# A change to a kernel

A Trainium2 kernel in raw Bass. Each change is traced through the code before it is run; then its result is given, and at the end why.

## The inputs

From the reference program:

~~~python
kernel_name = 'mk_prb_d2_jaxref_r8_c2f5c0'
~~~

The reference program's inputs, by name, type and shape:

~~~text
L0_attn_x: float32 [4, 512, 256]
L0_attn_wq: float32 [256, 256]
L0_attn_bq: float32 [256]
L0_attn_wk: float32 [256, 256]
L0_attn_bk: float32 [256]
L0_attn_wv: float32 [256, 256]
L0_attn_bv: float32 [256]
L0_attn_wo: float32 [256, 256]
L0_attn_bo: float32 [256]
L0_ffn_router_weight: float32 [32, 256]
L0_ffn_e_bias: float32 [32]
L0_ffn_Wg: float32 [32, 176, 256]
L0_ffn_Wu: float32 [32, 176, 256]
L0_ffn_Wd: float32 [32, 256, 176]
L0_ffn_sWg: float32 [352, 256]
L0_ffn_sWu: float32 [352, 256]
L0_ffn_sWd: float32 [256, 352]
L1_attn_Wq: float32 [16, 256]
L1_attn_Wk: float32 [16, 256]
L1_attn_Wog: float32 [256, 256]
L1_attn_Wig: float32 [256, 256]
L1_attn_g_weight: float32 [256]
L1_ffn_gate_weight: float32 [8, 256]
L1_ffn_gate_w: float32 [8, 176, 256]
L1_ffn_up_w: float32 [8, 176, 256]
L1_ffn_down_w: float32 [8, 256, 176]
L1_ffn_sh_gate_w: float32 [352, 256]
L1_ffn_sh_up_w: float32 [352, 256]
L1_ffn_sh_down_w: float32 [256, 352]
~~~

## The kernel

This version passes the check below. Parts that the changes do not touch are left out, as marked.

~~~python
from contextlib import ExitStack
import numpy as np
import concourse.bass as bass
from concourse import mybir
F32 = mybir.dt.float32
I32 = mybir.dt.int32
U32 = mybir.dt.uint32
ALU = mybir.AluOpType
ACT = mybir.ActivationFunctionType
AX_X = mybir.AxisListType.X
P = 128
D = 256
KD = D // P
BATCH, SEQ = 4, 512
T = BATCH * SEQ
BLK = 512
NBLK = T // BLK
NT = T // P
# ... lines 19 to 104 left out
EXPERTS1_AT, TABLE1_AT, DECAY_AT = 0, 1, 3
# ... lines 106 to 117 left out
def build(nc, x_nat, w_attn, sh_gu0, sh_dn0, wgu0, wdn0, vecs, rows, consts, blank1, wgu1, wdn1, sh_gu1, sh_dn1, w_kq,
          w_og, out):
    with ExitStack() as ctx:
        def sem(name):
            return ctx.enter_context(nc.semaphore(name))
        banks = ctx.enter_context(nc.psum_tensor("banks", [P, 8, BLK], F32))
        bank = [banks[:, i, :] for i in range(8)]
# ... lines 125 to 235 left out
        qf = sums("qf", [P, BATCH, 2, BLK])
# ... lines 237 to 241 left out
        kq = dense1("kq", [P, KD, 2, BATCH, P])
# ... lines 243 to 263 left out
        q_bd = late("q_bd", [P, NCH, BATCH, CH])
        k_bd = late("k_bd", [P, NCH, BATCH, CH])
        e_bd = late("e_bd", [P, NCH, BATCH, CH])
# ... lines 267 to 321 left out
        placed = sem("placed")
# ... lines 323 to 325 left out
        slot_mm = sem("slot_mm")
# ... lines 327 to 335 left out
        sh_turned = sem("sh_turned")
# ... lines 337 to 391 left out
        chain = sem("chain")
# ... lines 393 to 420 left out
        def _(sp):
# ... lines 422 to 490 left out
            sp.wait_ge(placed, 1)
            experts_in(1)
            for b in range(BATCH):
                if b == BATCH - 2:
# ... lines 495 to 500 left out
                if b == BATCH - 2:
                    for g in range(AHEAD):
                        block_rows(g)
            sp.wait_ge(acc_st, 16 * BATCH)
# ... lines 505 to 553 left out
        def _(pool):
# ... lines 555 to 591 left out
            pool.wait_ge(placed, 1)
# ... lines 593 to 609 left out
            pool.wait_ge(acc_st, 16 * BATCH)
# ... lines 611 to 619 left out
            pool.wait_ge(summed, 1)
            v.memset(q_bd[:], 0.0)
            v.memset(k_bd[:], 0.0)
            v.memset(e_bd[:], 0.0).then_inc(bd_clear, 1)
            v.memset(s_st[:, 0, :], 0.0).then_inc(state_clear, 1)
            pool.wait_ge(ids_made, 5)
            pool.wait_ge(xg_blank[1], 16 * BLANK_STORES[1])
            pool.wait_ge(nat_normed, 2 * NBLK)
            pool.wait_ge(w_done, 3)
            pool.wait_ge(placed, 2)
            for k in range(TOPK1):
                for t in range(NT):
                    scatter_rows(1, t, k, scattered)
            for g in range(NB0, ALL_BLOCKS):
                add_rows(g)
        @block.tensor
        def _(pe):
            eye = cst[:, C_ID:C_ID + P]
            def to_width(c, k):
                pe.wait_ge(nat_normed, c + 1)
                if c % NBLK:
                    pe.wait_ge(normed, 2 * c + k - 1)
                for j in range(4):
                    mm = pe.transpose(width_bank(k)[:, j * P:(j + 1) * P],
                                      tok[:, 4 * (c % NBLK) + j, k * P:(k + 1) * P], eye)
                mm.then_inc(width_tp, 1)
            def gates(c):
                n = c // NBLK
                w, many = (shw1, GATES1) if n else (shw0, GATES0)
                pe.wait_ge(normed, 2 * c + 2)
                pe.wait_ge(shared_in[n], 32 if n else 16)
                for t in range(4 * c, 4 * c + 4):
                    if t % NT >= len(GATE_BANKS):
                        pe.wait_ge(sh_silu, t - len(GATE_BANKS) + 1)
                    for k in range(KD):
                        mm = pe.matmul(gate_bank(t)[:, 0:many], xn[:, k, t % NT * P:(t % NT + 1) * P],
                                       w[:, k, 0:many], start=k == 0, stop=k == 1)
                    mm.then_inc(sh_gate_mm, 1)
            def slot_sums(n):
                pe.wait_ge(upto_done, n + 1)
                pe.wait_ge(const_made, 2)
                if n:
                    pe.wait_ge(kq_act, 1)
                experts, u, m = (E1, upto1, mask1) if n else (E0, upto, mask)
                rank_ = bank[7][:, 0:NT * experts]
                pe.matmul(rank_, ones[:], u[:].rearrange("p e t -> p t e"),
                          start=True, stop=False, skip_group_check=True)
                pe.matmul(rank_, cst[:, C_NEGL:C_NEGL + P], m[:].rearrange("p e t -> p t e"),
                          start=False, stop=True, skip_group_check=True)
                pe.matmul(bank[6][:, D:D + experts], ones[:], u[:, :, NT - 1],
                          start=True, stop=True, skip_group_check=True).then_inc(slot_mm, 1)
            def expert_row(n):
                pe.wait_ge(expert_done, n + 1)
                if n:
                    pe.wait_ge(sh_added, TABLE1_AT)
                    mm = pe.matmul(bank[6][0:1, D:D + COLS1], e_col1[:], cst[:, C_ID:C_ID + COLS1],
                                   start=True, stop=True, skip_group_check=True)
                else:
                    for j, cols in enumerate((P, COLS0 - P)):
                        mm = pe.matmul(bank[6][0:1, D + j * P:D + j * P + cols], e_col[:, j, :],
                                       cst[:, C_ID:C_ID + cols], start=True, stop=True, skip_group_check=True)
                mm.then_inc(table_mm, 1)
            def shared_up(t):
                if t == NT:
                    pe.wait_ge(sh_silu, 2 * NT)
                if t >= NT + 2:
                    pe.wait_ge(sh_hid, t - 1)
                for k in range(KD):
                    mm = pe.matmul(bank[2 * (t % 2) + 1][:, 0:SHARED], xn[:, k, t % NT * P:(t % NT + 1) * P],
                                   shw1[:, k, GATES1:SHARED1_W], start=k == 0, stop=k == 1)
                mm.then_inc(sh_up_mm, 1)
            def shared_turn(t):
                pe.wait_ge(sh_hid, t + 1)
                pe.wait_ge(sh_turned, t)
                for c, at in enumerate((0, P, SHARED - P)):
                    mm = pe.transpose(bank[4][:, c * P:(c + 1) * P], silu_of(t)[:, at:at + P], eye)
                mm.then_inc(sh_tp, 1)
            def shared_down(t):
                pe.wait_ge(sh_turned, t + 1)
                if t >= NT + 2:
# ... lines 700 to 715 stand in the diff
            def query_product(b, m):
                if b >= 2:
                    pe.wait_ge(q_biased, 2 * (b - 2) + m + 1)
                else:
                    pe.wait_ge(sh_silu, 2 * len(GATE_BANKS) + 2 * b + m + 1)
                for k in range(KD):
                    mm = pe.matmul(bank[2 * (b % 2) + m][:], w0[:, k, m * P:(m + 1) * P], xn[:, k, blk(b)],
                                   start=k == 0, stop=k == 1)
                mm.then_inc(q_mm, 1)
            pe.wait_ge(const_in, 16)
            for c in range(NBLK):
                to_width(c, 0)
                to_width(c, 1)
                if c >= 1:
                    gates(c - 1)
            gates(NBLK - 1)
            pe.wait_ge(weights0_in, 32)
            for b in range(BATCH):
                query_product(b, 0)
                if b == BATCH - 1:
                    slot_sums(0)
                query_product(b, 1)
            def kv_product(t):
                b, j = divmod(t, 4)
                if t >= 2:
                    pe.wait_ge(kv_biased, t - 1)
                else:
                    pe.wait_ge(q_biased, 2 * (BATCH - 2) + t + 1)
                for k in range(KD):
                    mm = pe.matmul(bank[j % 2][:], xn[:, k, t * P:(t + 1) * P], w0[:, k, D:3 * D],
                                   start=k == 0, stop=k == 1)
                mm.then_inc(kv_mm, 1)
            def up_product(t):
                if t >= 1:
                    pe.wait_ge(sh_hid, t)
                else:
                    pe.wait_ge(q_biased, 2 * BATCH)
                for k in range(KD):
                    mm = pe.matmul(bank[3][:, 0:SHARED], xn[:, k, t * P:(t + 1) * P],
                                   shw0[:, k, GATES0:SHARED0_W], start=k == 0, stop=k == 1)
                mm.then_inc(sh_up_mm, 1)
            def hidden_turn(t):
                b, j = divmod(t, 4)
                pe.wait_ge(sh_hid, t + 1)
                if b == BATCH - 1:
                    pe.wait_ge(kv_biased, NT)
                    pe.wait_ge(sh_turned, t - 1)
                elif j < 2:
                    pe.wait_ge(attn_turned, 2 * b + j + 1)
                else:
                    pe.wait_ge(sh_turned, t)
                for c, at in enumerate((0, P, SHARED - P)):
                    mm = pe.transpose(turn_bank(t)[:, c * P:(c + 1) * P], gates0[:, t, at:at + P], eye)
                mm.then_inc(sh_tp, 1)
            def state_product(b, hb):
                pe.wait_ge(kv_full, b + 1)
                if b >= 1:
                    pe.wait_ge(state_masked, 2 * b)
                for j in range(4):
                    mm = pe.matmul(bank[4][:, hb * KVW:hb * KVW + P + 1], kv[:, b % 2, j, hb, 0:P],
                                   kv[:, b % 2, j, 2 + hb, 0:P + 1], start=j == 0, stop=j == 3,
                                   skip_group_check=True)
                mm.then_inc(state_mm, 1)
            def ratio_product(t):
                b, j = divmod(t, 4)
                pe.wait_ge(state_masked, 2 * b + 2)
                pe.wait_ge(q_full, b + 1)
                if t >= 1:
                    pe.wait_ge(attn_nat, t)
                for hb in range(2):
                    mm = pe.matmul(bank[5][:, hb * SW:(hb + 1) * SW], qf[:, b, hb, j * P:(j + 1) * P],
                                   state[:, hb, :], start=True, stop=True, skip_group_check=True)
                mm.then_inc(ratio_mm, 1)
            def attn_turn(b, k):
                pe.wait_ge(attn_nat, 4 * b + 4)
                if b == 0 and k == 0:
                    pe.wait_ge(table_done, 1)
                elif b == BATCH - 1 and k == 1:
                    pe.wait_ge(attn_turned, 2 * b + 1)
                else:
# ... lines 796 to 799 left out
            def out_product(t):
                result = out_bank(t)[:, 0:D]
                pe.wait_ge(sh_turned, t + 1)
                if t == 1:
                    pe.wait_ge(placed, 1)
                if t >= 2:
                    pe.wait_ge(attn_added, t - 1)
                for c in range(SC):
                    pe.matmul(result, sh_t[:, t % 2, c, :], shd0[:, c, :], start=c == 0, stop=False,
                              skip_group_check=True)
                b, j = divmod(t, 4)
                pe.wait_ge(attn_turned, 2 * b + 2)
                for k in range(KD):
                    mm = pe.matmul(result, at_[:, k, j * P:(j + 1) * P], w0[:, k, 3 * D:4 * D],
                                   start=False, stop=k == 1, skip_group_check=True)
                mm.then_inc(projected, 1)
            for b in range(BATCH + 2):
                now, before, last = b < BATCH, 1 <= b <= BATCH, b >= 2
# ... lines 818 to 881 left out
                if k == 1:
                    mm.then_inc(x_tp, 1)
            def block_up(g, k):
                if k == 0:
                    pe.wait_ge(xt_done, g + 1)
                    if g == 0:
                        pe.wait_ge(attn_added, NT - 1)
                    if g >= 2:
                        pe.wait_ge(hid_done, g - 1)
                    if g == 0:
                        pe.wait_ge(w_in[0], 16)
                    if g in loaded:
                        pe.wait_ge(weights_ready, loaded[g])
                    if g == ALL_READY_AT:
                        for c, (low, high) in enumerate(W_CHUNKS):
                            pe.wait_ge(w_in[c], 16 * (high - low) if c == 2 else 16)
                        for c in range(len(D_CHUNKS)):
                            pe.wait_ge(wd_in[c], 16)
                    if g == NB0:
                        pe.wait_ge(gu1_in, 32)
                w = gu1 if g >= NB0 else wgu
                mm = pe.matmul(bank[2 + g % 2][:, 0:2 * F0], xt[:, g % 2, k, :],
                               w[:, bass.ds(expert[g], 1), k, :].rearrange("p a n -> p (a n)"),
                               start=k == 0, stop=k == 1, skip_group_check=True)
                if k == 1:
                    mm.then_inc(gu_mm, 1)
            def block_hidden_turn(g, c):
                if c == 0:
                    pe.wait_ge(hid_done, g + 1)
                    if g >= 1:
                        pe.wait_ge(ht_done, g)
                mm = pe.transpose(bank[6][0:FH, c * P:(c + 1) * P], hb_[:, g % 2, c * FH:(c + 1) * FH], eye)
                if c == 1:
                    mm.then_inc(ht_tp, 1)
            def block_down(g, c):
                if c == 0:
                    pe.wait_ge(ht_done, g + 1)
                    if g == 0:
                        pe.wait_ge(attn_added, NT)
                    if g == 0:
                        pe.wait_ge(wd_in[0], 16)
                    if g >= 1:
                        pe.wait_ge(y_done, g)
                w = (dn1 if g >= NB0 else wd)[:, bass.ds(expert[g], 1), c, :].rearrange("p a n -> p (a n)")
                mm = pe.matmul(bank[7][:, 0:D], ht[:, g % 2, c, :], w, start=c == 0, stop=c == 1,
                               skip_group_check=True)
                if c == 1:
                    mm.then_inc(d_mm, 1)
            def blocks_begin(low):
                for g in (low, low + 1):
                    expert_of(g)
                    block_turn(g, 0)
                    block_turn(g, 1)
                block_up(low, 0)
                block_up(low, 1)
            def block_front(g, low, high):
                if g + 2 < high:
                    expert_of(g + 2)
                if g + 1 < high:
                    block_up(g + 1, 0)
                if g + 2 < high:
                    block_turn(g + 2, 0)
                if g + 1 < high:
                    block_up(g + 1, 1)
                if g + 2 < high:
                    block_turn(g + 2, 1)
            def block_back(g, low, high):
                for c in range(2):
                    if low <= g - 1 < high:
                        block_down(g - 1, c)
                    if g < high:
                        block_hidden_turn(g, c)
            pe.wait_ge(table_done, 2)
            blocks_begin(0)
            for g in range(NB0 + 1):
                block_front(g, 0, NB0)
                block_back(g, 0, NB0)
            def recurrence_product(w):
                if w == 0:
                    pe.wait_ge(normed, 4 * NBLK)
# ... lines 962 to 971 stand in the diff
                    to_width(NBLK + c, k)
                if c >= 1:
# ... lines 974 to 981 stand in the diff
            def chunk_scores(c):
                if c == 0:
                    pe.wait_ge(gla_ready, 1)
                    pe.wait_ge(sh_hid, 2 * NT)
                    pe.wait_ge(sh_added, NT)
                else:
                    pe.wait_ge(ke_done, c)
                    pe.wait_ge(s_done, c)
                if c >= 2:
                    pe.wait_ge(go_silu, c - 1)
                pe.transpose(bank[5][:, D:D + P], flat(e_bd, c), eye)
                pe.matmul(bank[0][:, 0:P], flat(k_bd, c), flat(q_bd, c), start=True, stop=True,
                          skip_group_check=True).then_inc(sc_mm, 1)
            def chunk_output(c):
                pe.wait_ge(ke_done, c + 1)
                pe.wait_ge(sc_done, c + 1)
                if c >= 1:
                    pe.wait_ge(s_done, c)
                    pe.wait_ge(o_done, c)
                    pe.wait_ge(o_turned, c)
                else:
                    pe.wait_ge(state_clear, 1)
                pe.matmul(bank[0][:, D:2 * D], ke[:, c % 2, :], tok[:, c, :], start=True, stop=True,
                          skip_group_check=True).then_inc(upd_mm, 1)
                pe.matmul(bank[1][:, 0:D], sc[:, c % 2, :], tok[:, c, :], start=True, stop=False,
                          skip_group_check=True)
                pe.matmul(bank[1][:, 0:D], flat(q_bd, c), s_st[:, c % 2, :], start=False, stop=True,
                          skip_group_check=True).then_inc(o_mm, 1)
            def chunk_turn(c):
                pe.wait_ge(o_done, c + 1)
                if c >= 1:
                    pe.wait_ge(o_turned, c)
                for k in range(KD):
                    mm = pe.transpose(bank[1][:, D + k * P:D + (k + 1) * P], o_nat[:, c % 2, k * P:(k + 1) * P], eye)
                mm.then_inc(o_tp, 1)
            def chunk_gate(c):
                if c >= 1:
                    pe.wait_ge(go_silu, c)
                else:
                    pe.wait_ge(og_in, 16)
                pe.wait_ge(ke_done, min(c + 2, NCH))
                for k in range(KD):
                    pe.matmul(bank[5][:, 0:D], xn[:, k, c * P:(c + 1) * P], og[:, k, D:2 * D],
                              start=k == 0, stop=False, skip_group_check=True)
                pe.wait_ge(o_turned, c + 1)
                for k in range(KD):
                    mm = pe.matmul(bank[5][:, 0:D], o_t[:, c % 2, k, :], og[:, k, 0:D],
                                   start=False, stop=k == 1, skip_group_check=True)
                mm.then_inc(go_mm, 1)
            def recur(n):
                c, odd = divmod(n - GLA_AT, 2)
                if odd:
                    if 0 <= c < NCH:
                        chunk_output(c)
                    if 0 <= c - 1 < NCH:
                        chunk_gate(c - 1)
                else:
                    if 0 <= c < NCH:
                        chunk_scores(c)
                    if 0 <= c - 1 < NCH:
                        chunk_turn(c - 1)
            for n in range(GLA_AT, GLA_AT + LEAD):
                recur(n)
            blocks_begin(NB0)
            for n in range(STEPS1):
                block_front(NB0 + n, NB0, ALL_BLOCKS)
                if n >= GLA_AT:
                    recur(n + LEAD)
                block_back(NB0 + n, NB0, ALL_BLOCKS)
        @block.scalar
        def _(act):
            v = nc.scalar
            eps = cst[:, C_EPS:C_EPS + 1]
            def norm_std(c):
                tiles = slice(4 * (c % NBLK), 4 * (c % NBLK) + 4)
                act.wait_ge(var_done, c + 1)
                v.activation(rstd[:, tiles], mean_var[:, tiles, 1], ACT.Sqrt, bias=eps).then_inc(std_done, 1)
            def norm_apply(c):
                act.wait_ge(rstd_done, c + 1)
                at = 4 * (c % NBLK)
# ... lines 1062 to 1106 left out
            for b in range(BATCH):
# ... lines 1108 to 1122 left out
            for b in range(BATCH + 2):
# ... lines 1124 to 1129 left out
                if b < BATCH:
# ... lines 1131 to 1242 left out
        def _(dve):
# ... lines 1244 to 1321 left out
            def place(n):
# ... lines 1323 to 1342 left out
                v.tensor_scalar(ints[:], tops[:, :, 0:k], -1.0, None, ALU.add).then_inc(placed, 1)
# ... lines 1344 to 1387 left out
            def expert_table(n):
                dve.wait_ge(table_mm, n + 1)
                cols = COLS1 if n else COLS0
                v.tensor_copy((table1 if n else table)[0:1, 0:cols], bank[6][0:1, D:D + cols]).then_inc(table_done, 1)
# ... lines 1392 to 1406 left out
            def shared_hidden(t):
                dve.wait_ge(sh_silu, t + 1)
                dve.wait_ge(sh_up_mm, t + 1)
                up = bank[3 if t < NT else 2 * (t % 2) + 1][:, 0:SHARED]
                v.tensor_tensor(silu_of(t), silu_of(t), up, ALU.mult).then_inc(sh_hid, 1)
            def shared_add(t):
                dve.wait_ge(sh_dn_mm, t - NT + 1)
                x = acc[:, t % NT, :]
                v.tensor_tensor(x, bank[5 + t % 2][:, 0:D], x, ALU.add).then_inc(sh_added, 1)
# ... lines 1416 to 1483 left out
            for b in range(BATCH + 2):
                now, before, last = b < BATCH, 1 <= b <= BATCH, b >= 2
                if now:
                    kv_bias(4 * b)
                    shared_hidden(4 * b)
# ... lines 1489 to 1498 left out
                if now:
                    shared_hidden(4 * b + 1)
# ... lines 1501 to 1509 left out
                if now:
                    shared_hidden(4 * b + 2)
# ... lines 1512 to 1518 left out
                if now:
                    shared_hidden(4 * b + 3)
# ... lines 1521 to 1530 left out
                if b == 1:
                    expert_table(0)
# ... lines 1533 to 1580 left out
            for c in range(NBLK):
                if c + 1 < NBLK:
                    sum_up(c + 1)
                norm_scale(NBLK + c)
                if c + 1 < NBLK:
                    norm_stats(NBLK + c + 1)
            v.memset(tot1[:], 0.0).then_inc(summed, 1)
            def group_order(gr):
                a, b = (wide1[:, i, :].rearrange("p (t a b) -> p t a b", a=G1, b=G1) for i in range(2))
                shape = [P, NT, G1, G1]
                mine = gr.unsqueeze(3).to_broadcast(shape)
                other = gr.unsqueeze(2).to_broadcast(shape)
                tri = cst[:, C_TRI:C_TRI + G1 * G1].rearrange("p (a b) -> p a b", b=G1).unsqueeze(1).to_broadcast(shape)
                v.tensor_tensor(a, other, mine, ALU.is_gt)
                link(v.tensor_tensor(b, other, mine, ALU.is_equal))
                link(v.tensor_tensor(b, b, tri, ALU.mult))
                link(v.tensor_tensor(a, a, b, ALU.add))
                return a
            def route1(piece):
                total = tot1[:]
                two = pick1[:].rearrange("p t (g e) -> p t g e", g=G1)
                if piece == 0:
                    for t in range(NT, 2 * NT):
                        logits(t)
                    dve.wait_ge(logits_out, 2 * NT)
                    link(v.tensor_reduce(total[:, :, 0], score1[:], AX_X, ALU.max))
                    v.tensor_tensor(score1[:], score1[:], total.to_broadcast([P, NT, E1]), ALU.subtract)\
                        .then_inc(score_done, 1)
                elif piece == 1:
                    dve.wait_ge(softmax_exp, 1)
                    link(v.tensor_reduce(total[:, :, 0], pick1[:], AX_X, ALU.add))
                    link(v.reciprocal(total, total))
                    link(v.tensor_tensor(pick1[:], pick1[:], total.to_broadcast([P, NT, E1]), ALU.mult))
                    link(v.tensor_tensor(group1[:], two[:, :, :, 0], two[:, :, :, 1], ALU.max))
                    a = group_order(group1[:])
                    link(v.tensor_reduce(rank1[:, :, 0:G1], a, AX_X, ALU.add))
                    link(v.tensor_scalar(group1[:], rank1[:, :, 0:G1], float(TOPG1), None, ALU.is_lt))
                    link(v.tensor_tensor(rep1[:].rearrange("p t (g e) -> p t g e", g=G1), two,
                                         group1[:].unsqueeze(3).to_broadcast([P, NT, G1, E1 // G1]), ALU.mult))
                elif piece == 2:
                    for t in range(NT):
                        last = v.max(top1[:, t, :], rep1[:, t, :])
                    link(last)
                    link(v.memset(top1[:, :, TOPK1:8], 3e38))
                    for t in range(NT):
                        last = v.match_replace(rank1[:, t, :], top1[:, t, :], rep1[:, t, :], -3e38)
                    link(last)
                    link(v.tensor_tensor(mask1[:].rearrange("p e t -> p t e"), rank1[:], rep1[:], ALU.not_equal))
                elif piece == 3:
                    v.tensor_tensor(tokw[:, :, ROW_W:ROW_W + E1], rep1[:], mask1[:].rearrange("p e t -> p t e"), ALU.mult)\
                        .then_inc(w_done, 1)
            def decays(part_):
                decay, firsts = std[:, 0, :], std[:, 1, :]
                starts = cst[:, C_START:C_START + SEQ]
                h = SEQ // 2
                if part_ == 0:
                    dve.wait_ge(kq_act, 3)
                    link(v.tensor_tensor(firsts, decay, starts, ALU.mult))
                    link(v.tensor_tensor(decay, decay, firsts, ALU.subtract))
                    link(v.tensor_tensor_scan(run[:], decay, firsts, 0.0, ALU.mult, ALU.add))
                elif part_ == 1:
                    link(v.reciprocal(firsts[:, 0:h], run[:, 0:h]))
                elif part_ == 2:
                    link(v.reciprocal(firsts[:, h:SEQ], run[:, h:SEQ]))
                elif part_ == 3:
                    v.scalar_tensor_tensor(out=rec_q[:], in0=rec_q[:], scalar=GLA_SCALE, in1=run[:],
                                           op0=ALU.mult, op1=ALU.mult)
                    link(v.tensor_tensor(rec_k[:], rec_k[:], firsts, ALU.mult))
                    ends_ = run[:].rearrange("p (c s) -> p c s", s=CH)[:, :, CH - 1:CH]
                    v.tensor_tensor(decay.rearrange("p (c s) -> p c s", s=CH),
                                    rec_k[:].rearrange("p (c s) -> p c s", s=CH),
                                    ends_.to_broadcast([P, NCH, CH]), ALU.mult).then_inc(decays_done, 1)
                else:
                    dve.wait_ge(decays_done, 1)
                    dve.wait_ge(bd_clear, 1)
                    for b in range(2 * (part_ - 4), 2 * (part_ - 4) + 2):
                        r = slice(CH * b, CH * b + CH)
                        for dst, src in ((q_bd, rec_q[:]), (k_bd, rec_k[:]), (e_bd, decay)):
                            cp = v.tensor_copy(dst[r, :, b, :], src[r, :].rearrange("p (c s) -> p c s", s=CH))
                    if part_ == 5:
# ... lines 1661 to 1681 stand in the diff
                dve.wait_ge(sc_mm, c + 1)
                if c >= 2:
                    dve.wait_ge(o_mm, c - 1)
                v.tensor_tensor(sc[:, c % 2, :], bank[0][:, 0:P], cst[:, C_CAUSAL:C_CAUSAL + P], ALU.mult)\
                    .then_inc(sc_done, 1)
            def chunk_state(c):
                dve.wait_ge(upd_mm, c + 1)
                if c == 0:
                    dve.wait_ge(state_clear, 1)
                else:
                    dve.wait_ge(s_done, c)
                    dve.wait_ge(o_mm, c)
                v.scalar_tensor_tensor(out=s_st[:, (c + 1) % 2, :], in0=s_st[:, c % 2, :],
                                       scalar=run[:, (c + 1) * CH - 1:(c + 1) * CH], in1=bank[0][:, D:2 * D],
                                       op0=ALU.mult, op1=ALU.add).then_inc(s_done, 1)
            def chunk_gated(c):
                dve.wait_ge(go_silu, c + 1)
                v.tensor_tensor(y_pre[:, c % (2 * GROUP), :], o_nat[:, c % 2, :], g_sil[:, c % 2, :], ALU.mult)\
                    .then_inc(y_gated, 1)
            def group_square(q):
                dve.wait_ge(sq_done, GROUP * q + GROUP)
                at = GROUP * q % (2 * GROUP)
                v.tensor_reduce(tot1[:, GROUP * q:GROUP * q + GROUP, 0], square[:, at:at + GROUP, :], AX_X, ALU.add)\
                    .then_inc(ms_done, 1)
            def gate_weight(low, high):
                dve.wait_ge(y_gated, high)
                at = low % (2 * GROUP)
                y = y_pre[:, at:at + high - low, :]
                return v.tensor_tensor(y, y, row[:, R_GW:R_GW + D].unsqueeze(1).to_broadcast([P, high - low, D]),
                                       ALU.mult)
            def group_add(q):
                at = GROUP * q % (2 * GROUP)
                tiles = slice(GROUP * q, GROUP * q + GROUP)
                dve.wait_ge(rms_std, q + 1)
                last = v.reciprocal(rstd[:, tiles], rstd[:, tiles])
                if q < NBLK - 1:
                    last = gate_weight(GROUP * q, GROUP * q + GROUP)
                link(last)
                for c in range(GROUP):
                    t = GROUP * q + c
                    last = v.scalar_tensor_tensor(out=acc[:, t, :], in0=y_pre[:, at + c, :], scalar=rstd[:, t:t + 1],
                                                  in1=acc[:, t, :], op0=ALU.mult, op1=ALU.add)
                last.then_inc(y_added, 1)
            def sum_first(q):
                dve.wait_ge(fin_early, 16)
                if q < NBLK - 1:
                    dve.wait_ge(y_added, q + 1)
                tiles = slice(4 * q, 4 * q + 4)
                link(v.tensor_tensor(acc[:, tiles], acc[:, tiles], fin_a[:, tiles], ALU.add))
            def sum_last(q):
                tiles = slice(4 * q, 4 * q + 4)
                dve.wait_ge(quarter_in[q], 48)
                if q == NBLK - 1:
                    dve.wait_ge(y_added, NBLK)
                v.tensor_tensor(acc[:, tiles], acc[:, tiles], fin_b[:, tiles], ALU.add).then_inc(fin_added, 1)
            def recur(n):
                c, odd = divmod(n - GLA_AT, 2)
                if odd:
                    if 0 <= c < NCH - 1:
                        chunk_state(c)
                    if 0 <= c - 1 < NCH:
                        chunk_gated(c - 1)
                    if c == NCH:
                        gate_weight(NCH - 1, NCH)
                        sum_last(2)
                    elif c >= GROUP and c % GROUP == 0:
                        group_square(c // GROUP - 1)
                else:
                    if 0 <= c < NCH:
                        chunk_mask(c)
                    if c >= GROUP + 1 and (c - 1) % GROUP == 0:
                        group_add((c - 1) // GROUP - 1)
                    if c == NCH:
                        group_square(NBLK - 1)
                        gate_weight(NCH - GROUP, NCH - 1)
                        sum_last(0)
                        sum_last(1)
                    if c == NCH + 1:
                        sum_last(NBLK - 1)
                if FIN_A_AT <= n < FIN_A_AT + NBLK:
# ... lines 1762 to 1816 left out
def _by_batch(a):
    out = np.zeros((P, KD, 2, BATCH, P), np.float32)
    w = a.reshape(2, HEAD, KD, P).transpose(3, 2, 0, 1)
    for b in range(BATCH):
        out[:, :, :, b, CH * b:CH * b + HEAD] = w
    return out
def kernel(**inputs):
# ... lines 1824 to 1830 left out
    data = {
        "x_nat": _by_place(a["L0_attn_x"].reshape(BATCH, NCH, CH, D)),
# ... lines 1833 to 1860 left out
    return _by_place(got.reshape(BATCH, CH, NCH, D)).reshape(BATCH, SEQ, D)
~~~

## The check

Each version is built for the chip and then run in the instruction-level simulator with its race detector on. The run must end, and the outputs must be finite and agree with the reference within bounds. A version can fail by a data race, a semaphore race, a deadlock, NaN or inf, wrong values, a read of memory that it has not written, or a refusal by the build. The simulator fills memory that was never written with NaN and refuses most reads of bytes that still belong to an earlier tile.

## Change 1, to the kernel above

~~~diff
--- before.py
+++ after.py
@@ -700,16 +700,17 @@
                     pe.wait_ge(sh_added, t - NT - 1)
                 if t == NT:
                     pe.wait_ge(kq_act, 2)
+                if t == NT + 1:
+                    pe.wait_ge(placed, 2)
                 for c in range(SC):
                     mm = pe.matmul(bank[5 + t % 2][:, 0:D], sh_t[:, t % 2, c, :], shd1[:, c, :],
                                    start=c == 0, stop=c == SC - 1, skip_group_check=True)
                 mm.then_inc(sh_dn_mm, 1)
             def shared_tiles1():
-                shared_up(NT)
                 for t in range(NT, 2 * NT):
                     shared_turn(t)
-                    if t + 1 < 2 * NT:
-                        shared_up(t + 1)
+                    if t + 2 < 2 * NT:
+                        shared_up(t + 2)
                     shared_down(t)
                     if t - NT == TABLE1_AT:
                         expert_row(1)
@@ -962,10 +963,13 @@
                     pe.wait_ge(kq_in, 16)
                     pe.wait_ge(sh_silu, NT + 2 * len(GATE_BANKS))
                 for b in range(BATCH):
+                    if w and b == BATCH // 2:
+                        slot_sums(1)
                     for k in range(KD):
                         mm = pe.matmul(bank[7 - 2 * w].rearrange("p (i s) -> p i s", s=CH), kq[:, k, w, b, :],
                                        xn[:, k, :].rearrange("p (i b s) -> p b i s", b=BATCH, s=CH)[:, b],
-                                       start=b == 0 and k == 0, stop=b == BATCH - 1 and k == 1)
+                                       start=b == 0 and k == 0, stop=b == BATCH - 1 and k == 1,
+                                       skip_group_check=True)
                 mm.then_inc(kq_mm, 1)
             for c in range(NBLK):
                 for k in range(KD):
@@ -974,8 +978,9 @@
                     gates(NBLK + c - 1)
             gates(2 * NBLK - 1)
             recurrence_product(0)
+            shared_up(NT)
+            shared_up(NT + 1)
             recurrence_product(1)
-            slot_sums(1)
             shared_tiles1()
             def flat(a, c):
                 return a[:, c].rearrange("p b s -> p (b s)")
@@ -1661,21 +1666,22 @@
                         cp.then_inc(gla_ready, 1)
             def shared_tiles1():
                 for t in range(NT):
-                    shared_hidden(NT + t)
-                    if t >= 1:
-                        shared_add(NT + t - 1)
+                    if t + 2 < NT:
+                        shared_hidden(NT + t + 2)
+                    if t == TABLE1_AT:
+                        expert_table(1)
+                    shared_add(NT + t)
                     if t == EXPERTS1_AT:
                         block_experts(1)
-                    if t == TABLE1_AT:
-                        expert_table(1)
                     if DECAY_AT - 1 <= t < DECAY_AT + 5:
                         decays(t - DECAY_AT + 1)
-                shared_add(2 * NT - 1)
             route1(0)
             route1(1)
             route1(2)
             count_up(1)
             route1(3)
+            shared_hidden(NT)
+            shared_hidden(NT + 1)
             place(1)
             shared_tiles1()
             def chunk_mask(c):
~~~

### Trace

1. Hunks in order.
   - PE `shared_down`: new wait `placed >= 2` at t=17 (NT=16).
   - PE `shared_tiles1`: the up products run two tiles ahead (banks 1 and 3, `sh_up_mm`).
   - `recurrence_product`: `slot_sums(1)` (banks 7 and 6, `slot_mm`) enters w=1 at b=2, and `skip_group_check` is added.
   - PE top level: `shared_up(16)` and `shared_up(17)` go between the two recurrence products, and the separate `slot_sums(1)` is removed.
   - DVE `shared_tiles1`: hidden(t+2) runs ahead, `expert_table(1)` goes before `shared_add(17)`, and the trailing add is folded into the loop.
   - DVE top level: hidden(16) and hidden(17) go before `place(1)`.

2. Does the split recurrence group stay intact? For w=1 the destination is `bank[7 - 2 * w]`, bank 5, with start only at b=0, k=0 and stop at b=3, k=1. After four matmuls `slot_sums(1)` writes bank 7 columns from 0 and bank 6 columns from D. The Trainium skill's PSUM page says that a first matmul clears written bits over its own 2 KiB bank only. Bank 5's bits therefore survive, and b=2 and b=3 keep adding. The checker flag is set on both sides.

3. Is bank 7 free for `slot_sums(1)`? It held recurrence product 0. The function waits `kq_act >= 1`, and `kq_mm` reached 1 at the end of product 0, before `shared_up(16)`. The first evacuation can meet its input. `u` and `m` are covered by `upto_done >= 2`. The values match the old ones.

4. Could the early slot sums close a cycle? `kq_mm` value 2 now comes after `upto_done >= 2`. DVE reaches `count_up(1)` after `route1(1)`, which waits `softmax_exp`, an ACT signal. If ACT evacuated product 1 before it issued the softmax exponential, ACT would wait for PE, PE for DVE and DVE for ACT. The ACT order lies in left-out lines 1131 to 1242. The printed lines show no such order, so this stays a residual risk and not a finding.

5. Do the early `shared_up` calls overwrite live data? t=16 writes bank 1 and t=17 writes bank 3. The old position came after `slot_sums(1)`, hence after routing; now only `sh_silu >= 32` stands in front. Might a logits reader still hold a gate bank? `gates` reuses these banks with only `pe.wait_ge(sh_silu, t - len(GATE_BANKS) + 1)`, so that semaphore already has to cover every reader of a gate tile. With 32 all gate tiles are covered. Operands `xn` and `shw1` were awaited by `gates` through `normed` and `shared_in[1]`.

6. First trips on both queues.
   - DVE issues `route1(3)`, hidden(16) (needs `sh_up_mm >= 17`), hidden(17) (needs 18), then `place(1)`.
   - PE issues up(16) and up(17) before product 1, so neither hidden needs the slot sums. `place(1)` then uses the slot sums, which need only `upto_done` 2 and `kq_act` 1, both from earlier work.
   - PE turn(16) needs `sh_hid >= 17`. up(18) waits `sh_hid >= 17` and reuses bank 1 after hidden(16) read it. down(16) waits `kq_act >= 2` for bank 5.
   - DVE t=0: hidden(18) needs up(18), which precedes down(16) on PE; then add(16), then `block_experts(1)`.

   No circular wait among these.

7. Bank 6 against `place(1)`. hidden(17) used to follow `place(1)` and `block_experts(1)` on DVE, which held down(17) back through turn(17). That implicit order is gone. down(17) writes `bank[6][:, 0:D]` while DVE may read the totals at column D of the same bank. The PSUM page makes two engines on one bank and quadrant a collision even at disjoint columns. The new `pe.wait_ge(placed, 2)` holds it until the instruction on `ints`, the printed increment of `placed`; DVE is in order, so earlier PSUM reads of `place(1)` are past. Could `block_experts(1)` read bank 6 later? Its body is left out. No printed line shows such a read.

8. Does waiting for `placed` inside down(17) block anything DVE needs first? `place(1)` precedes the DVE tile loop and depends on slot sums already issued. It closes.

9. The table row. PE after down(17) runs `expert_row(1)`: waits `expert_done >= 2`, given by DVE t=0, and `sh_added >= 1`, given by add(16). It writes bank 6. Could add(17) be reading bank 6 meanwhile, since `sh_dn_mm` is already 2? DVE t=1 now does hidden(19), then `expert_table(1)` with `table_mm >= 2`, then add(17). The read waits behind the PE write. hidden(19) needs up(19), issued before down(17). This reordering is what keeps bank 6 clean.

10. After the table, down(19) is the next bank 6 writer, and it waits `sh_added >= 2`, meaning add(17) is done, with the table copy earlier on the same queue. down(18) to bank 5 waits `sh_added >= 1`, add(16).

11. Middle trip t=24.
    - PE turn(24) waits `sh_hid >= 25` and `sh_turned >= 24`. up(26) writes bank 1 after `sh_hid >= 25`, so hidden(24) has read that bank. down(24) writes bank 5 after `sh_added >= 7`, covering add(22).
    - DVE at loop index 8: hidden(26) needs up(26), then add(24) needs down(24).

    Concurrent accesses land in different banks: 1 against 3, and 5 against 6. Bank 4 keeps its `sh_turned` guard.

12. Last trips. PE issues up(31) in iteration 29, then none. DVE index 13 does hidden(31), and indices 14 and 15 only add. The totals are 16 hidden and 16 adds, as before. `chunk_scores(0)` waiting `sh_hid >= 32` and `sh_added >= 16` is met. The decays still run at indices 2 to 7 after `kq_act >= 3`, and PE product 1 is finished well before then.

13. Buffers `silu_of(t)` and `sh_t`. The in-place hidden product follows `sh_silu >= t + 1`. PE already requires all 32 silus before up(16), so ACT cannot depend on a phase 1 `sh_hid` for them. `sh_t` slots alternate, filled before `sh_turned`, and DVE's lead does not let PE turn faster than `sh_turned`.

14. Weighing. Bank ownership, counts and both unrolled queues agree, and each lost implicit order has a replacement. The riskiest new access is down(17) into bank 6 beside `place(1)`, closed by `pe.wait_ge(placed, 2)`. The table read is closed by `expert_table(1)` standing before add(17). The unseen ACT order in step 4 could turn this into a deadlock, and an unseen bank 6 read in `block_experts` could make a race. Neither is shown. The forecast is a pass.

Verdict before the run: it passes the check (chance of passing: 77 in 100).

### Result

The version passed the check.

## Why change 1 passed

A near version failed with a data race:

~~~text
PsumBankConflict: PSUM bank conflict (core 0): PE WRITE(banks) and the earlier DVE READ(banks) both use PSUM bank 6, partitions 0-31, and nothing orders them: the earlier instruction is DVE instruction #797 and engine PE is only synchronized with DVE instructions through #796.
Prior Instruction I-20072 : DVE TensorTensor wait:S[slot_mm]>=2 out=[dt.float32@over1_158_set:[[128, 128], [1, 128]]] in=[dt.float32@banks_set+3328:[[4096, 128], [1, 8], [0, 16]], dt.float32@cst_60_set+1049:[[1139, 128], [0, 8], [1, 16]]] op=AluOpType.is_gt  update:S[chain]++1
[cut]
~~~

From that version to this one:

~~~diff
--- before.py
+++ after.py
@@ -701,4 +701,6 @@
                 if t == NT:
                     pe.wait_ge(kq_act, 2)
+                if t == NT + 1:
+                    pe.wait_ge(placed, 2)
                 for c in range(SC):
                     mm = pe.matmul(bank[5 + t % 2][:, 0:D], sh_t[:, t % 2, c, :], shd1[:, c, :],
@@ -962,8 +964,11 @@
                     pe.wait_ge(sh_silu, NT + 2 * len(GATE_BANKS))
                 for b in range(BATCH):
+                    if w and b == BATCH // 2:
+                        slot_sums(1)
                     for k in range(KD):
                         mm = pe.matmul(bank[7 - 2 * w].rearrange("p (i s) -> p i s", s=CH), kq[:, k, w, b, :],
                                        xn[:, k, :].rearrange("p (i b s) -> p b i s", b=BATCH, s=CH)[:, b],
-                                       start=b == 0 and k == 0, stop=b == BATCH - 1 and k == 1)
+                                       start=b == 0 and k == 0, stop=b == BATCH - 1 and k == 1,
+                                       skip_group_check=True)
                 mm.then_inc(kq_mm, 1)
             for c in range(NBLK):
@@ -976,5 +981,4 @@
             shared_up(NT)
             shared_up(NT + 1)
-            slot_sums(1)
             recurrence_product(1)
             shared_tiles1()
@@ -1665,9 +1669,9 @@
                     if t + 2 < NT:
                         shared_hidden(NT + t + 2)
+                    if t == TABLE1_AT:
+                        expert_table(1)
                     shared_add(NT + t)
                     if t == EXPERTS1_AT:
                         block_experts(1)
-                    if t == TABLE1_AT:
-                        expert_table(1)
                     if DECAY_AT - 1 <= t < DECAY_AT + 5:
                         decays(t - DECAY_AT + 1)
~~~

The easiest break is bank 6. Running `shared_up` and `shared_hidden` ahead lets PE reach `shared_down(17)` while DVE is still in `place(1)`. That product writes `bank[5 + t % 2][:, 0:D]`, which is bank 6, columns 0 to 255. DVE is reading the totals there: offset 3328 is 6 * 512 + 256, so bank 6, column D.

The near version shows this. Its DVE instruction waits `S[slot_mm]>=2` and reads `banks_set+3328`, while PE is synchronized with DVE only through #796 and the read is #797. Likely #796 is `shared_hidden(17)`, awaited through `sh_hid >= 18`, and the write is `shared_down(17)`; the message does not name the PE instruction. The columns are disjoint, but the message counts the bank, and the Trainium skill's PSUM page says that two engines on one bank and quadrant collide even at disjoint columns.

`pe.wait_ge(placed, 2)` at t = 17 holds the write until the last printed operation of `place(1)`, behind the read on the DVE queue.

A second bank 6 pair is closed too. `expert_row(1)` writes the bank after `shared_down(17)` and waits only `expert_done >= 2` and `sh_added >= 1`. With `expert_table(1)` ahead of `shared_add(17)`, DVE waits `table_mm >= 2` before that read. By the printed code, the near version's opposite order left that pair open; its message reports only the other pair.

On a chip. No chip run of this version is shown, and a pass in the simulator leaves that open.

The trace in hindsight. The forecast was right, and step 7 decided it: it found the lost order and the `placed` wait. Steps 9 and 10 closed the table pair.

One step is false. Step 6 says the slot sums "need only `upto_done` 2 and `kq_act` 1"; `slot_sums` also waits `const_made >= 2`. `slot_sums(0)` already waited for the same value, so nothing changes.

Step 4 rested on ACT lines left out, step 7 partly on the unprinted body of `block_experts`, and step 5 inferred from `gates` that `sh_silu` covers every gate bank reader. The pass settles, for the simulator, that no deadlock arises from the earlier slot sums and that no bank 6 or gate bank read is left unordered.

To carry over. When a software-pipelined stage is moved ahead of another stage on one engine, list for each PSUM bank the reads of the stage it overtook. Check that the first later PE write to that bank waits on a semaphore raised after those reads, even at disjoint columns.
